# A change to a kernel

A Trainium2 kernel in raw Bass. Each change is traced through the code before it is run; then its result is given, and at the end why.

## The inputs

From the reference program:

~~~python
kernel_name = 'mk_seq_preln_d1_jaxref_r4_e9fa6a'
~~~

The reference program's inputs, by name, type and shape:

~~~text
L0_attn_x: float32 [2, 2048, 256]
L0_attn_Wq: float32 [256, 256]
L0_attn_bq: float32 [256]
L0_attn_Wk: float32 [256, 256]
L0_attn_bk: float32 [256]
L0_attn_Wv: float32 [256, 256]
L0_attn_bv: float32 [256]
L0_attn_Wo: float32 [256, 256]
L0_attn_bo: float32 [256]
L0_ffn_rW1: float32 [256, 512]
L0_ffn_rb1: float32 [512]
L0_ffn_rW2: float32 [512, 4]
L0_ffn_rb2: float32 [4]
L0_ffn_We1: float32 [4, 256, 1024]
L0_ffn_be1: float32 [4, 1024]
L0_ffn_We2: float32 [4, 1024, 256]
L0_ffn_be2: float32 [4, 256]
~~~

## The kernel

This version passes the check below. Parts that the changes do not touch are left out, as marked.

~~~python
from contextlib import ExitStack
import numpy as np
import concourse.bass as bass
from concourse import mybir
F32 = mybir.dt.float32
F32R = mybir.dt.float32r
BF16 = mybir.dt.bfloat16
ALU = mybir.AluOpType
ACT = mybir.ActivationFunctionType
AXIS = mybir.AxisListType
P = 128
BATCH, SEQ, DIM = 2, 2048, 256
HEADS = 16
HD = DIM // HEADS
TOKENS = BATCH * SEQ
TILES = TOKENS // P
BT = 4
BLOCK = BT * P
BLOCKS = TOKENS // BLOCK
BPS = SEQ // BLOCK
ST = SEQ // P
KD = DIM // P
NHEADS = BATCH * HEADS
EXPERTS, HIDDEN, RHID = 4, 1024, 512
MH = HIDDEN // P
MR = RHID // P
JUMP, LOCAL_STRENGTH, WINDOW, EPS = 0.6, 0.4, 3, 1e-10
LN_EPS = 1e-5
PIECES = 3
PIECE_RUNS = (3, 2, 1)
STACK = HD * sum(PIECE_RUNS)
STACK_DMAS = 2 * len(PIECE_RUNS)
SROWS = STACK + PIECES
WIN = P + 2 * WINDOW
BAND = BT * WIN + 2 * WINDOW
LOOK = 20
SHIFT_AT = 13
QUAD = 32
GATE_STEPS = 13
def ds(start, size):
    return bass.ds(start, size)
def twice(engine, pairs, body):
    with engine.Fori(0, pairs - 1) as i:
        body(i, False)
    body(pairs - 1, True)
# ... lines 46 to 52 left out
def load_stack(sp, dram, q_stack, k_stack, n, signal):
    row = 0
    for j, run in enumerate(PIECE_RUNS):
        span = slice(row, row + run * HD)
        sp.dma_start(q_stack[span, :], dram["qk_pieces"][0, ds(n, 1), :, 0:run, :].squeeze(0)
                     .rearrange("d c t -> c d t")).then_inc(signal, 16)
        sp.dma_start(k_stack[span, :], dram["qk_pieces"][1, ds(n, 1), :, j:j + 1, :].squeeze(0)
                     .rearrange("d c t -> c d t").broadcast_to([run, HD, SEQ])).then_inc(signal, 16)
        row += run * HD
def project(nc, ctx, dram, keep):
    def sb(name, shape, dt=F32):
        return ctx.enter_context(nc.sbuf_tensor(name, shape, dt))
    def sem(name):
        return ctx.enter_context(nc.semaphore(name))
    x_sb, v_sb, ident, max_q, max_k = (keep[n] for n in ("x", "v", "ident", "max_q0", "max_k0"))
    w = {n: sb(f"w_{n}", [P, KD, DIM]) for n in "qkv"}
    bias_qk = sb("bias_qk", [P, 2, KD])
    bias_v = sb("bias_v", [P, DIM])
    half = sb("half", [P, BT])
    stats = [sb(f"stats{u}", [P, BT, 6]) for u in range(2)]
    mv = [sb(f"mv{u}", [P, BT, 2]) for u in range(2)]
    var = [sb(f"var{u}", [P, BT]) for u in range(2)]
    rstd = [sb(f"rstd{u}", [P, BT]) for u in range(2)]
    xn = [sb(f"xn{u}", [P, BT, DIM]) for u in range(2)]
    xnT = [sb(f"xnT{u}", [P, KD, BLOCK]) for u in range(2)]
    pieces = [sb(f"pieces{u}", [P, 2, KD, PIECES, BLOCK], BF16) for u in range(2)]
    rest = [sb(f"rest{m}", [P, BLOCK]) for m in range(KD)]
    psum = ctx.enter_context(nc.psum_tensor("psum_project", [P, 8, BLOCK], F32))
    ps_t = psum[:, 0:2, :]
    ps_v = [psum[:, 2, :], psum[:, 3, :]]
    ps_qk = [psum[:, 4 + j, :] for j in range(2 * KD)]
    QK = 2 * KD
    VB = 2
    ident_in, weights_in, biases_in, pool_set = sem("ident_in"), sem("weights_in"), sem("biases_in"), sem("pool_set")
    v_w_in = sem("v_w_in")
    x_in = [sem(f"x_in{u}") for u in range(2)]
    stats_done, mv_done, var_ready, rstd_ready = sem("stats_done"), sem("mv_done"), sem("var_ready"), sem("rstd_ready")
    xn_ready, t_ready, xnT_ready = sem("xn_ready"), sem("t_ready"), sem("xnT_ready")
    v_ready, v_read = sem("v_ready"), sem("v_read")
    qk_ready, piece1, qk_read, piece2, piece3 = (sem(n) for n in (
        "qk_ready", "piece1", "qk_read", "piece2", "piece3"))
    stored = [sem(f"stored{u}") for u in range(2)]
    first_stack = sem("first_stack")
    pairs = BLOCKS // 2
    def peeled(engine, body):
        body(0, True, False)
        with engine.Fori(1, pairs - 1) as i:
            body(i, False, False)
        body(pairs - 1, False, True)
    block = ctx.enter_context(nc.Block())
    @block.sync
    def _(sp):
        def load_x(n, u):
            sp.dma_start(x_sb[:, ds(n * BT, BT), :],
                         dram["x"].rearrange("(n p) f -> p n f", p=P)[:, ds(n * BT, BT), :]).then_inc(x_in[u], 16)
        def load_w(n, signal):
            sp.dma_start(w[n][:], dram[f"w{n}T"].rearrange("(k p) n -> p k n", p=P)).then_inc(signal, 16)
        load_x(0, 0)
        sp.dma_start(ident[:], dram["ident"]).then_inc(ident_in, 16)
        load_w("q", weights_in)
        load_x(1, 1)
        load_w("k", weights_in)
        for dst, src in ((bias_qk[:, 0, :], dram["bq"]), (bias_qk[:, 1, :], dram["bk"]),
                         (bias_v[:], dram["bv"].rearrange("(o f) -> o f", o=1).partition_broadcast(P)),
                         (keep["jump"][:], dram["jump"])):
            sp.dma_start(dst, src).then_inc(biases_in, 16)
        load_w("v", v_w_in)
        with sp.Fori(1, pairs) as i:
            for u in range(2):
                sp.wait_ge(x_in[u], 16 * i)
                load_x(2 * i + u, u)
        for seq in range(BATCH):
            with sp.Fori(seq * BPS // 2, (seq + 1) * BPS // 2) as i:
                for u in range(2):
                    n = 2 * i + u
                    for qk in range(2):
                        for m in range(KD):
                            sp.wait_ge(piece3, QK * n + 2 * qk + m + 1)
                            head = seq * HEADS + m * (HEADS // KD)
                            dst = dram["qk_pieces"][qk, head:head + HEADS // KD, :, :, ds((n % BPS) * BLOCK, BLOCK)]
                            sp.dma_start(dst.rearrange("h d c t -> (h d) c t"), pieces[u][:, qk, m, :, :]).then_inc(stored[u], 16)
            for u in range(2):
                sp.wait_ge(stored[u], 16 * QK * (seq + 1) * BPS // 2)
            if seq == 0:
                load_stack(sp, dram, max_q, max_k, 0, first_stack)
        sp.wait_ge(first_stack, 16 * STACK_DMAS)
    @block.gpsimd
    def _(pool):
        nc.gpsimd.memset(half[:], -0.5).then_inc(pool_set, 1)
        nc.gpsimd.memset(v_sb[:, :, 0, :], 0.0).then_inc(pool_set, 1)
        nc.gpsimd.memset(v_sb[:, :, ST + 1, :], 0.0).then_inc(pool_set, 1)
        pool.wait_ge(pool_set, 3)
        with pool.Fori(0, pairs) as i:
            for u in range(2):
                pool.wait_ge(var_ready, 2 * i + u + 1)
                nc.gpsimd.tensor_tensor(rstd[u][:], var[u][:], half[:], ALU.pow).then_inc(rstd_ready, 1)
    @block.vector
    def _(dve):
        count = dve.alloc_register("project_count")
        def normalise(i, u):
            n = 2 * i + u
            wait_apart(dve, count, x_in[u], 16 * (i + 1), pool_set, 1)
            for t in range(BT):
                last = nc.vector.bn_stats(stats[u][:, t, :], x_sb[:, ds(n * BT + t, 1), :].squeeze(1))
            last.then_inc(stats_done, 1)
            wait_apart(dve, count, stats_done, n + 1, pool_set, 1)
            for t in range(BT):
                last = nc.vector.bn_aggr(mv[u][:, t, :], stats[u][:, t, :])
            last.then_inc(mv_done, 1)
            dve.wait_ge(mv_done, n + 1)
            nc.vector.tensor_scalar_add(var[u][:], mv[u][:, :, 1], LN_EPS).then_inc(var_ready, 1)
            dve.wait_ge(rstd_ready, n + 1)
            if not (isinstance(n, int) and n < 2):
                dve.wait_ge(t_ready, n - 1)
            for t in range(BT):
                last = nc.vector.tensor_scalar(xn[u][:, t, :], x_sb[:, ds(n * BT + t, 1), :].squeeze(1),
                                               mv[u][:, t, 0:1], rstd[u][:, t:t + 1], ALU.subtract, ALU.mult)
            last.then_inc(xn_ready, 1)
        def take_v(n):
            head = (n // BPS) * HEADS
            for vb in range(VB):
                dve.wait_ge(v_ready, VB * n + vb + 1)
                for t in range(2):
                    kt = 1 + (n % BPS) * BT + 2 * vb + t
                    last = nc.vector.tensor_tensor(
                        v_sb[:, ds(head, HEADS), ds(kt, 1), :].squeeze(2),
                        ps_v[vb][:, t * DIM:(t + 1) * DIM].rearrange("p (h d) -> p h d", d=HD),
                        bias_v[:].rearrange("p (h d) -> p h d", d=HD), ALU.add)
                last.then_inc(v_read, 1)
        def split_qk(n, u):
            for qk in range(2):
                for m in range(KD):
                    j = 2 * qk + m
                    if not (isinstance(n, int) and n == 0 and qk == 0):
                        dve.wait_ge(piece3, QK * n + j - KD + 1)
                    dve.wait_ge(piece1, QK * n + j + 1)
                    nc.vector.scalar_tensor_tensor(rest[m][:], ps_qk[j], bias_qk[:, qk, m:m + 1],
                                                   pieces[u][:, qk, m, 0, :], ALU.add, ALU.subtract
                                                   ).then_inc(qk_read, 1)
                for m in range(KD):
                    dve.wait_ge(qk_read, QK * n + 2 * qk + m + 1)
                    nc.vector.tensor_copy(pieces[u][:, qk, m, 1, :], rest[m][:]).then_inc(piece2, 1)
                for m in range(KD):
                    dve.wait_ge(piece2, QK * n + 2 * qk + m + 1)
                    nc.vector.tensor_tensor(pieces[u][:, qk, m, 2, :], rest[m][:], pieces[u][:, qk, m, 1, :],
                                            ALU.subtract).then_inc(piece3, 1)
        dve.wait_ge(pool_set, 1)
        for u in range(2):
            normalise(0, u)
        def body(i, first, last):
            for u in range(2):
                n = 2 * i + u
                if first and u == 0:
                    dve.wait_ge(biases_in, 16 * 4)
                if not last:
                    normalise(i + 1, u)
                split_qk(n, u)
                take_v(n)
        peeled(dve, body)
    @block.scalar
    def _(act):
        def copy_T(n, u):
            act.wait_ge(t_ready, n + 1)
            nc.scalar.activation(xnT[u][:], ps_t, ACT.Copy).then_inc(xnT_ready, 1)
        copy_T(0, 0)
        act.wait_ge(biases_in, 16 * 4)
        def body(i, first, last):
            for u in range(2):
                n = 2 * i + u
                if not (last and u):
                    copy_T(n + 1, 1 - u)
                if not first:
                    act.wait_ge(stored[u], 16 * QK * i)
                for qk in range(2):
                    for m in range(KD):
                        act.wait_ge(qk_ready, QK * n + 2 * qk + m + 1)
                        nc.scalar.activation(pieces[u][:, qk, m, 0, :], ps_qk[2 * qk + m], ACT.Identity,
                                             bias=bias_qk[:, qk, m:m + 1]).then_inc(piece1, 1)
        peeled(act, body)
    @block.tensor
    def _(pe):
        def transposes(n, u):
            pe.wait_ge(xn_ready, n + 1)
            if not (isinstance(n, int) and n == 0):
                pe.wait_ge(xnT_ready, n)
            for k in range(KD):
                for t in range(BT):
                    last = nc.tensor.transpose(ps_t[:, k, t * P:(t + 1) * P],
                                               xn[u][:, t, k * P:(k + 1) * P], ident[:])
            last.then_inc(t_ready, 1)
        pe.wait_ge(ident_in, 16)
        transposes(0, 0)
        pe.wait_ge(weights_in, 16 * 2)
        def body(i, first, last):
            for u in range(2):
                n = 2 * i + u
                if not (last and u):
                    transposes(n + 1, 1 - u)
                pe.wait_ge(xnT_ready, n + 1)
                for qk in range(2):
                    for m in range(KD):
                        j = 2 * qk + m
                        if not (first and u == 0):
                            pe.wait_ge(qk_read, QK * (n - 1) + j + 1)
                        for k in range(KD):
                            done = nc.tensor.matmul(ps_qk[j], w["qk"[qk]][:, k, m * P:(m + 1) * P], xnT[u][:, k, :],
                                                    start=k == 0, stop=k == KD - 1)
                        done.then_inc(qk_ready, 1)
                if first and u == 0:
                    pe.wait_ge(v_w_in, 16)
                for vb in range(VB):
                    if not (first and u == 0):
                        pe.wait_ge(v_read, VB * (n - 1) + vb + 1)
                    for t in range(2):
                        for k in range(KD):
                            done = nc.tensor.matmul(ps_v[vb][:, t * DIM:(t + 1) * DIM],
                                                    xnT[u][:, k, (2 * vb + t) * P:(2 * vb + t + 1) * P],
                                                    w["v"][:, k, :], start=k == 0, stop=k == KD - 1)
                    done.then_inc(v_ready, 1)
        peeled(pe, body)
def attend(nc, ctx, dram, keep):
    def sb(name, shape, dt=F32):
        return ctx.enter_context(nc.sbuf_tensor(name, shape, dt))
    def sem(name):
        return ctx.enter_context(nc.semaphore(name))
    x_sb, v_sb, o_sb, ident, ident16 = (keep[n] for n in ("x", "v", "o", "ident", "ident16"))
    max_q = [keep["max_q0"], sb("max_q1", [STACK, SEQ], BF16)]
    max_k = [keep["max_k0"], sb("max_k1", [STACK, SEQ], BF16)]
    score_q = [sb(f"score_q{u}", [SROWS, SEQ], BF16) for u in range(2)]
    score_k = [sb(f"score_k{u}", [SROWS, SEQ], BF16) for u in range(2)]
    w_o, w_r1_hi, w_r1_lo, w_r2, b_r1 = (keep[n] for n in ("w_o", "w_r1_hi", "w_r1_lo", "w_r2", "b_r1"))
    w_r1 = sb("w_r1", [P, KD, RHID])
    bias_o = sb("bias_o", [P, DIM])
    v_ones = [sb(f"v_ones{u}", [P, ST, QUAD]) for u in range(2)]
    probs = [sb(f"probs{c}", [P, SEQ]) for c in range(2)]
    heads_sb = sb("heads_sb", [P, BLOCK])
    heads_tok = sb("heads_tok", [P, BLOCK])
    part_max = sb("part_max", [P, ST, 2])
    neg_max = sb("neg_max", [P, ST])
    shift = sb("shift", [P, PIECES, ST], BF16)
    shift_rest = sb("shift_rest", [P, ST])
    shift_row = sb("shift_row", [PIECES * ST, P], BF16)
    inv_sum = sb("inv_sum", [P, ST])
    psum = ctx.enter_context(nc.psum_tensor("psum_attend", [P, 8, BLOCK], F32))
    ps_s = [psum[:, c, :] for c in range(3)]
    ps_o = psum[:, 3, :]
    ps_m = [psum[:, 4:6, :], psum[:, 6:8, :]]
    ps_tr = psum[:, 7, :]
    ps_shift = ps_tr[0:PIECES * ST, 0:P // 2].bitcast(BF16)
    CH = BPS
    ones_set = sem("ones_set")
    route_in, route_split = sem("route_in"), sem("route_split")
    max_in = [sem(f"max_in{u}") for u in range(2)]
    score_in = [sem(f"score_in{u}") for u in range(2)]
    shift_in = [sem(f"shift_in{u}") for u in range(2)]
    v_in = sem("v_in")
    m_ready, m_read = sem("m_ready"), sem("m_read")
    shift_step, shift_ready = sem("shift_step"), sem("shift_ready")
    shift_tr, shift_copied = sem("shift_tr"), sem("shift_copied")
    s_ready, exp_done = sem("s_ready"), sem("exp_done")
    pv_done = sem("pv_done")
    o_copied = sem("o_copied")
    o_tr, tok_copied = sem("o_tr"), sem("tok_copied")
    inv_ready = sem("inv_ready")
    tok_used = sem("tok_used")
    pairs = NHEADS // 2
    PV_OPEN = 2
    POOL_SET = 6
    block = ctx.enter_context(nc.Block())
    @block.sync
    def _(sp):
        def load_shift(m, u):
            sp.wait_ge(shift_copied, m + 1)
            for c in range(PIECES):
                sp.dma_start(score_q[u][STACK + c:STACK + c + 1, :].rearrange("o (t q) -> o t q", q=P),
                             shift_row[c * ST:(c + 1) * ST, :]).then_inc(shift_in[u], 16)
        load_stack(sp, dram, score_q[0], score_k[0], 0, score_in[0])
        load_stack(sp, dram, max_q[1], max_k[1], 1, max_in[1])
        load_stack(sp, dram, score_q[1], score_k[1], 1, score_in[1])
        for dst, src in ((w_o[:], dram["woT"].rearrange("(k p) n -> p k n", p=P)),
                         (w_r1[:], dram["rW1"].rearrange("(k p) n -> p k n", p=P)),
                         (w_r2[:], dram["rW2"].rearrange("(k p) n -> p k n", p=P)),
                         (b_r1[:], dram["rb1"]),
                         (bias_o[:], dram["bo"].rearrange("(o f) -> o f", o=1).partition_broadcast(P))):
            sp.dma_start(dst, src).then_inc(route_in, 16)
        load_shift(0, 0)
        def body(i, last):
            for u in range(2):
                n = 2 * i + u
                if not last:
                    sp.wait_ge(m_ready, 2 * ST * (n + 1))
                    load_stack(sp, dram, max_q[u], max_k[u], n + 2, max_in[u])
                if not (last and u):
                    load_shift(n + 1, 1 - u)
                if not last:
                    sp.wait_ge(s_ready, CH * ST * (n + 1))
                    load_stack(sp, dram, score_q[u], score_k[u], n + 2, score_in[u])
        twice(sp, pairs, body)
    @block.gpsimd
    def _(pool):
        for u in range(2):
            nc.gpsimd.memset(v_ones[u][:], 1.0).then_inc(ones_set, 1)
            pool.wait_ge(ones_set, 2 * u + 1)
            nc.gpsimd.memset(score_k[u][STACK:SROWS, :], 1.0).then_inc(ones_set, 1)
            pool.wait_ge(ones_set, 2 * u + 2)
        nc.gpsimd.tensor_copy(ident16[:], ident[:]).then_inc(ones_set, 1)
        pool.wait_ge(ones_set, 5)
        nc.gpsimd.memset(heads_sb[:], 1.0).then_inc(o_copied, 1)
        pool.wait_ge(o_copied, 1)
        def stage(n, u):
            nc.gpsimd.tensor_copy(v_ones[u][:, :, 0:HD], v_sb[:, ds(n, 1), 1:ST + 1, :].squeeze(1)
                                  ).then_inc(v_in, 1)
        stage(0, 0)
        pool.wait_ge(v_in, 1)
        stage(1, 1)
        pool.wait_ge(route_in, 16 * 5)
        nc.gpsimd.tensor_copy(w_r1_hi[:], w_r1[:]).then_inc(route_split, 1)
        pool.wait_ge(route_split, 1)
        nc.gpsimd.tensor_tensor(w_r1_lo[:], w_r1[:], w_r1_hi[:].bitcast(F32), ALU.subtract).then_inc(route_split, 1)
        pool.wait_ge(route_split, 2)
        nc.gpsimd.tensor_tensor(x_sb[:], x_sb[:], bias_o[:].unsqueeze(1).broadcast_to([P, TILES, DIM]),
                                ALU.add).then_inc(route_split, 1)
        pool.wait_ge(route_split, 3)
        with pool.Fori(0, pairs - 1) as i:
            for u in range(2):
                n = 2 * i + u
                pool.wait_ge(pv_done, ST * (n + 1) + PV_OPEN)
                pool.wait_ge(v_in, n + 2)
                stage(n + 2, u)
    @block.vector
    def _(dve):
        def maxima(g, t):
            for p in range(2):
                dve.wait_ge(m_ready, 2 * g + p + 1)
                nc.vector.tensor_reduce(part_max[:, t, p:p + 1], ps_m[p].rearrange("q b f -> q (b f)"),
                                        axis=AXIS.X, op=ALU.max).then_inc(m_read, 1)
# ... lines 389 to 405 left out
        def normalise(n):
            tok = heads_tok[:].rearrange("p (c b e) -> p c b e", c=BT, b=BPS)
            inv = inv_sum[:].rearrange("p (c b) -> p c b", c=BT)
            dve.wait_ge(tok_copied, n + 1)
            nc.vector.reciprocal(inv, tok[:, :, :, HD]).then_inc(inv_ready, 1)
            dve.wait_ge(inv_ready, n + 1)
            out = o_sb[:, ds(n, 1), :, :].squeeze(1).rearrange("p (b c) d -> p c b d", c=BT)
            nc.vector.tensor_tensor(out, tok[:, :, :, 0:HD], inv.unsqueeze(3).broadcast_to([P, BT, BPS, HD]),
                                    ALU.mult).then_inc(tok_used, 1)
# ... lines 415 to 419 left out
        def body(i, last):
            for u in range(2):
                n = 2 * i + u
                for kb in range(ST):
                    ahead = kb + LOOK - ST
                    if not (last and u + ahead // ST > 0):
                        maxima(ST * (n + 1) + ahead, ahead % ST)
                    if kb == 1:
                        normalise(n)
                    if ahead == ST - 1 and not (last and u):
                        split_shift(n + 1)
        twice(dve, pairs, body)
        normalise(NHEADS)
    @block.scalar
    def _(act):
        act.sem_inc(pv_done, PV_OPEN)
        act.sem_inc(tok_used, 1)
        def exp(n, kb, c):
            j = CH * kb + c
            if c == 0:
                act.wait_ge(pv_done, ST * n + kb - 1 + PV_OPEN)
            act.wait_ge(s_ready, CH * ST * n + j + 1)
            nc.scalar.activation(probs[kb % 2][:, c * BLOCK:(c + 1) * BLOCK], ps_s[j % 3], ACT.Exp,
                                 scale=float(HD) ** -0.5).then_inc(exp_done, 1)
        def copy_shift(m):
            act.wait_ge(shift_tr, m + 1)
            nc.scalar.activation(shift_row[:], ps_shift, ACT.Copy).then_inc(shift_copied, 1)
        def copy_tok(n):
            act.wait_ge(tok_used, n + 1)
            act.wait_ge(o_tr, n + 1)
            nc.scalar.activation(heads_tok[:], ps_tr, ACT.Copy).then_inc(tok_copied, 1)
        copy_shift(0)
        for c in range(CH):
            exp(0, 0, c)
        def body(i, last):
            for u in range(2):
                n = 2 * i + u
                for kb in range(1, ST):
                    for c in range(CH):
                        if c == CH - 1 and kb == 1:
                            copy_tok(n)
                        if c == CH - 1 and kb == SHIFT_AT + 1 and not (last and u):
                            act.wait_ge(shift_in[u], 16 * PIECES * (i + 1))
                            copy_shift(n + 1)
                        exp(n, kb, c)
                if not (last and u):
                    for c in range(CH):
                        exp(n + 1, 0, c)
                act.wait_ge(o_tr, n + 1)
                act.wait_ge(pv_done, ST * (n + 1) + PV_OPEN)
                nc.scalar.activation(heads_sb[:], ps_o, ACT.Copy).then_inc(o_copied, 1)
        twice(act, pairs, body)
        copy_tok(NHEADS)
    @block.tensor
    def _(pe):
        count = pe.alloc_register("attend_count")
        def maxima(g, t, u, p):
            if not isinstance(g, int) or g > 0:
                pe.wait_ge(m_read, 2 * g + p - 1)
            for j in range(2):
                c = 2 * p + j
                last = nc.tensor.matmul(ps_m[p][:, j, :], max_q[u][:, t * P:(t + 1) * P],
                                        max_k[u][:, c * BLOCK:(c + 1) * BLOCK], start=True, stop=True)
            last.then_inc(m_ready, 1)
        def scores(n, kb, u, c):
# ... lines 485 to 487 left out
            if not isinstance(used, int) or used > 0:
                pe.wait_ge(exp_done, used)
            nc.tensor.matmul(ps_s[j % 3], score_k[u][:, kb * P:(kb + 1) * P],
                             score_q[u][:, c * BLOCK:(c + 1) * BLOCK], start=True, stop=True).then_inc(s_ready, 1)
        def values(n, kb, u):
            pe.wait_ge(exp_done, CH * (ST * n + kb + 1))
            if kb == 0:
                pe.wait_ge(o_copied, n + 1)
            for j in range(BPS):
                last = nc.tensor.matmul(ps_o[QUAD * j:QUAD * (j + 1), :], v_ones[u][:, kb, :],
                                        probs[kb % 2][:, j * BLOCK:(j + 1) * BLOCK],
                                        start=kb == 0, stop=kb == ST - 1)
            last.then_inc(pv_done, 1)
        def transpose_shift(m):
            wait_apart(pe, count, shift_ready, m + 1, ones_set, POOL_SET - 1)
            nc.tensor.transpose(ps_shift, shift[:].rearrange("p c t -> p (c t)"), ident16[:]).then_inc(shift_tr, 1)
        def transpose_heads(n):
            pe.wait_ge(o_copied, n + 1)
            for c in range(BT):
                last = nc.tensor.transpose(ps_tr[:, c * P:(c + 1) * P], heads_sb[:, c * P:(c + 1) * P], ident[:])
            last.then_inc(o_tr, 1)
        for t in range(ST):
            for p in range(2):
                maxima(t, t, 0, p)
        pe.wait_ge(ones_set, POOL_SET - 1)
        pe.wait_ge(max_in[1], 16 * STACK_DMAS)
        for t in range(LOOK - ST):
            for p in range(2):
                if (t, p) == (1, 1):
                    pe.wait_ge(m_read, 2 * (ST + 1))
                    transpose_shift(0)
                    pe.wait_ge(shift_copied, 1)
                maxima(ST + t, t, 1, p)
        pe.wait_ge(score_in[0], 16 * STACK_DMAS)
        pe.wait_ge(shift_in[0], 16 * PIECES)
        for c in range(CH):
            scores(0, 0, 0, c)
        def body(i, last):
            for u in range(2):
                n = 2 * i + u
                pe.wait_ge(v_in, n + 1)
                for kb in range(ST):
                    ahead = kb + LOOK - ST
                    g, mu = ST * (n + 1) + ahead, (u + 1 + ahead // ST) % 2
                    more_maxima = not (last and u + ahead // ST > 0)
                    more_scores = not (last and u == 1 and kb == ST - 1)
                    nxt = (n, kb + 1, u) if kb < ST - 1 else (n + 1, 0, 1 - u)
                    if ahead == ST and more_maxima:
                        pe.wait_ge(max_in[mu], 16 * STACK_DMAS * (i + 1 + u))
                    if kb == ST - 1 and more_scores:
                        pe.wait_ge(score_in[1 - u], 16 * STACK_DMAS * (i + 1 + u))
                        pe.wait_ge(shift_in[1 - u], 16 * PIECES * (i + 1 + u))
                    if more_scores:
                        scores(*nxt, 0)
                    if more_maxima:
                        maxima(g, ahead % ST, mu, 0)
                    if more_scores:
                        for c in range(1, CH):
                            scores(*nxt, c)
                    transposes = kb == 0 or (kb == SHIFT_AT and not (last and u))
                    if transposes:
                        pe.wait_ge(m_read, 2 * g if more_maxima else 2 * ST * NHEADS)
                        if kb == 0:
                            transpose_heads(n)
                        else:
                            transpose_shift(n + 1)
                        values(n, kb, u)
                    if more_maxima:
                        if kb == 0:
                            pe.wait_ge(tok_copied, n + 1)
                        if kb == SHIFT_AT:
                            pe.wait_ge(shift_copied, n + 2)
                        maxima(g, ahead % ST, mu, 1)
                    if not transposes:
                        values(n, kb, u)
        twice(pe, pairs, body)
        pe.wait_ge(tok_copied, NHEADS)
        transpose_heads(NHEADS)
def route(nc, ctx, dram, keep):
    def sb(name, shape, dt=F32):
        return ctx.enter_context(nc.sbuf_tensor(name, shape, dt))
    def sem(name):
        return ctx.enter_context(nc.semaphore(name))
    x_sb, v_sb, o_sb, ident, jump = (keep[n] for n in ("x", "v", "o", "ident", "jump"))
# ... lines 572 to 586 left out
    psum = ctx.enter_context(nc.psum_tensor("psum_route", [P, 8, BLOCK], F32))
    ps_a = [psum[:, 0, :], psum[:, 1, :]]
    ps_w = psum[:, 2:4, :]
    ps_t = psum[:, 4:6, :]
# ... lines 591 to 608 left out
    def at_end(i, ahead):
        return isinstance(i, int) and i + ahead >= BLOCKS
    def at_start(i):
        return isinstance(i, int) and i == 0
    @block.sync
    def _(sp):
        sp.dma_start(band[:], dram["band"][0]).then_inc(band_in, 16)
        with sp.Fori(1, BLOCKS) as i:
            sp.wait_ge(a_ready[KD - 1], i)
            sp.dma_start(band[:], dram["band"][ds(i % BPS, 1)].squeeze(0)).then_inc(band_in, 16)
    @block.gpsimd
    def _(pool):
        nc.gpsimd.memset(half[:], -0.5).then_inc(half_set, 1)
        pool.wait_ge(half_set, 1)
        with pool.Fori(0, BLOCKS) as i:
            pool.wait_ge(var_ready, i + 1)
            nc.gpsimd.tensor_tensor(rstd[:], var[:], half[:], ALU.pow).then_inc(rstd_ready, 1)
    @block.scalar
    def _(act):
        def stage(i):
            heads, kt = (i // BPS) * HEADS, (i % BPS) * BT
            if not at_start(i):
                act.wait_ge(a_ready[KD - 1], i)
            def tiles(src, at, n):
                return src[:, ds(heads, HEADS), ds(at, n), :].rearrange("p h t d -> p t h d")
            def to(dst):
                return dst[:].rearrange("p t (h d) -> p t h d", d=HD)
            nc.scalar.activation(to(o_st), tiles(o_sb[:, 1:NHEADS + 1], kt, BT), ACT.Copy)
            nc.scalar.activation(to(v_st), tiles(v_sb, kt + 1, BT), ACT.Copy)
            for p0, p1, at in ((0, 64, kt + BT + 1), (64, 96, kt + BT + 1), (96, P, kt)):
                last = nc.scalar.activation(v_halo[p0:p1, :].rearrange("p (h d) -> p h d", d=HD),
                                            v_sb[p0:p1, ds(heads, HEADS), ds(at, 1), :].squeeze(2), ACT.Copy)
            last.then_inc(staged, 1)
        def copy_heads(i):
            for m in range(KD):
                act.wait_ge(a_ready[m], i + 1)
                if m == 0 and not at_start(i):
                    act.wait_ge(o_ready, i)
                nc.scalar.activation(attnT[:, m, :], ps_a[m], ACT.Copy).then_inc(a_copied[m], 1)
        def copy_hi(i):
            act.wait_ge(t_ready, i + 1)
            nc.scalar.activation(xT_hi[:, :, ds(i * BLOCK, BLOCK)], ps_t, ACT.Copy).then_inc(hi_ready, 1)
        def step(i):
            for m in range(MR):
                act.wait_ge(r_ready[m], i + 1)
                nc.scalar.activation(rh[:, m, :], ps_r[m % 2], ACT.Gelu, bias=b_r1[:, m:m + 1]
                                     ).then_inc(rh_ready[m], 1)
            if not at_end(i, 1):
                copy_hi(i + 1)
            act.wait_ge(lg_ready, i + 1)
            nc.scalar.activation(logitsT[:], ps_r[0], ACT.Copy).then_inc(lg_copied, 1)
            if not at_end(i, 3):
                stage(i + 3)
                copy_heads(i + 3)
        for i in range(3):
            stage(i)
            copy_heads(i)
            if i == 1:
                copy_hi(0)
        steps(act, step, 3)
    @block.vector
    def _(dve):
        count = dve.alloc_register("route_count")
        dve.wait_ge(half_set, 1)
        def read_logits(i):
            dve.wait_ge(lg_tr, i + 1)
            nc.vector.tensor_reduce(logits[:, ds(i * BT, BT), :],
                                    ps_r[1].rearrange("p (c j e) -> p c e j", c=BT, j=MR)[:, :, 0:EXPERTS, :],
                                    axis=AXIS.X, op=ALU.add).then_inc(lg_read, 1)
        def normalise(i):
            tiles = ds(i * BT, BT)
            dve.wait_ge(o_ready, i + 1)
            nc.vector.tensor_tensor(x_sb[:, tiles, :].rearrange("p t f -> p (t f)"),
                                    ps_w.rearrange("p b f -> p (b f)"),
                                    x_sb[:, tiles, :].rearrange("p t f -> p (t f)"), ALU.add).then_inc(residual, 1)
            wait_apart(dve, count, residual, i + 1, half_set, 1)
            for t in range(BT):
                last = nc.vector.bn_stats(stats[:, t, :], x_sb[:, ds(i * BT + t, 1), :].squeeze(1))
            last.then_inc(stat_step, 1)
            wait_apart(dve, count, stat_step, 2 * i + 1, half_set, 1)
            for t in range(BT):
                last = nc.vector.bn_aggr(mv[:, t, :], stats[:, t, :])
            last.then_inc(stat_step, 1)
            dve.wait_ge(stat_step, 2 * i + 2)
            nc.vector.tensor_scalar_add(var[:], mv[:, :, 1], LN_EPS).then_inc(var_ready, 1)
            if not at_start(i) and not (isinstance(i, int) and i == 1):
                read_logits(i - 2)
            dve.wait_ge(rstd_ready, i + 1)
            if not at_start(i):
                dve.wait_ge(t_ready, i)
            for t in range(BT):
                last = nc.vector.tensor_scalar(xn[:, t, :], x_sb[:, ds(i * BT + t, 1), :].squeeze(1),
                                               mv[:, t, 0:1], rstd[:, t:t + 1], ALU.subtract, ALU.mult)
            last.then_inc(xn_ready, 1)
        def step(i):
            cols = ds(i * BLOCK, BLOCK)
            dve.wait_ge(hi_ready, i + 1)
            nc.vector.tensor_tensor(xT_lo[:, :, cols], ps_t, xT_hi[:, :, cols].bitcast(F32), ALU.subtract
                                    ).then_inc(lo_ready, 1)
            if not at_end(i, 1):
                normalise(i + 1)
        normalise(0)
        steps(dve, step, 1)
        for i in range(BLOCKS - 2, BLOCKS):
            read_logits(i)
    @block.tensor
    def _(pe):
        def heads(i):
            pe.wait_ge(band_in, 16 * (i + 1))
            pe.wait_ge(staged, i + 1)
# ... lines 719 to 799 left out
def experts(nc, ctx, dram, keep):
    def sb(name, shape, dt=F32):
        return ctx.enter_context(nc.sbuf_tensor(name, shape, dt))
    def sem(name):
        return ctx.enter_context(nc.semaphore(name))
    LAG, PS_H, H, HALVES, Y = 2, 4, 2, 4, 2
# ... lines 806 to 813 left out
    before = sb("before", [P, 2, EXPERTS, EXPERTS])
# ... lines 815 to 823 left out
    psum = ctx.enter_context(nc.psum_tensor("psum_experts", [P, 8, BLOCK], F32))
# ... lines 825 to 848 left out
    def _(sp):
        def all_partitions(name, pattern):
            return dram[name].rearrange(pattern, o=1).partition_broadcast(P)
        we1 = [dram["We1"][e].rearrange("(k p) n -> p k n", p=P) for e in range(EXPERTS)]
        we2 = [dram["We2"][e].rearrange("(k p) n -> p k n", p=P) for e in range(EXPERTS)]
        for c, s in enumerate(cols):
            sp.dma_start(raw1[:, :, s], we1[0][:, :, s]).then_inc(part_in[c], 16)
            if c == 0:
                sp.dma_start(b_r2[:], all_partitions("rb2", "(o e) -> o e")).then_inc(logits_in, 16)
                sp.dma_start(b1[:], dram["be1"]).then_inc(const_in, 16)
        sp.dma_start(before[:], all_partitions("before", "(o c) e j -> o c e j")).then_inc(const_in, 16)
        for c, s in enumerate(rows):
            sp.dma_start(raw2[:, s, :], we2[0][:, s, :]).then_inc(part_in[CUT1 + c], 16)
        sp.dma_start(b2[:], all_partitions("be2", "(o e) f -> o e f")).then_inc(const_in, 16)
        for e in range(1, EXPERTS):
            if e == 1:
                sp.wait_ge(part_lo, CUT1 + CUT2)
            else:
                sp.wait_ge(lo_set, 2 * (e - 1))
            sp.dma_start(raw1[:], we1[e]).then_inc(raw_in, 16)
            sp.dma_start(raw2[:], we2[e]).then_inc(raw_in, 16)
        with sp.Fori(0, BLOCKS) as b:
            sp.wait_ge(acc_done, (EXPERTS - 1) * BLOCKS + b + 1)
            sp.dma_start(dram["out"].rearrange("(n p) f -> p n f", p=P)[:, ds(b * BT, BT), :],
                         x_sb[:, ds(b * BT, BT), :]).then_inc(out_stored, 16)
        sp.wait_ge(out_stored, 16 * BLOCKS)
    @block.gpsimd
    def _(pool):
        for e in range(1, EXPERTS):
            pool.wait_ge(raw_in, 32 * e)
            if e >= 2:
                pool.wait_ge(h_used, MH * BLOCKS * (e - 1) + HALVES)
            for n, (raw, w) in enumerate(((raw1, w1), (raw2, w2))):
                nc.gpsimd.tensor_copy(w[e % 2][0][:], raw[:]).then_inc(hi_set, 1)
                pool.wait_ge(hi_set, 2 * (e - 1) + n + 1)
                nc.gpsimd.tensor_tensor(w[e % 2][1][:], raw[:], w[e % 2][0][:].bitcast(F32), ALU.subtract
                                        ).then_inc(lo_set, 1)
                pool.wait_ge(lo_set, 2 * (e - 1) + n + 1)
    @block.scalar
    def _(act):
        act.sem_inc(lo_ready, H)
        def hi(c):
            raw, w_hi, w_lo = parts[c]
            act.wait_ge(part_in[c], 16)
            nc.scalar.activation(w_hi, raw, ACT.Copy).then_inc(part_hi, 1)
        act.wait_ge(shifted, 1)
        nc.scalar.activation(prob[:], prob[:], ACT.Exp).then_inc(exp_ready, 1)
        for c in range(CUT1 + CUT2):
            hi(c)
        act.wait_ge(const_in, 16 * 3)
        act.wait_ge(gate_step, GATE_STEPS)
        for e in range(EXPERTS):
            with act.Fori(0, BLOCKS) as b:
                for m in range(MH):
                    s = MH * (e * BLOCKS + b) + m
                    act.wait_ge(lo_ready, s + 1)
                    act.wait_ge(h_ready, s + 1)
                    nc.scalar.activation(h[m % H][:], ps_h[m % PS_H], ACT.Gelu, bias=b1[:, e, m:m + 1]
                                         ).then_inc(gelu_done, 1)
    @block.vector
    def _(dve):
        done = [0]
        def gate_op(instruction):
            instruction.then_inc(gate_step, 1)
            done[0] += 1
            dve.wait_ge(gate_step, done[0])
        def lo(c):
            raw, w_hi, w_lo = parts[c]
            dve.wait_ge(part_hi, c + 1)
            nc.vector.tensor_tensor(w_lo, raw, w_hi.bitcast(F32), ALU.subtract).then_inc(part_lo, 1)
# ... lines 919 to 953 left out
        def accumulate(e, b, u):
            n = e * BLOCKS + b
            if e > 0:
                dve.wait_ge(acc_done, n - BLOCKS + 1)
            for t in range(BT):
                acc, g = x_sb[:, ds(b * BT + t, 1), :].squeeze(1), gate[:, ds(b * BT + t, 1), e]
                if t == 0:
                    dve.wait_ge(y_ready, n + 1)
                elif t == 2:
                    dve.wait_ge(h_used, MH * (n + 1) + HALVES)
                nc.vector.scalar_tensor_tensor(acc, ps_y[u][t], g, acc, ALU.mult, ALU.add).then_inc(y_read, 1)
            for t in range(BT):
                acc, g = x_sb[:, ds(b * BT + t, 1), :].squeeze(1), gate[:, ds(b * BT + t, 1), e]
# ... lines 967 to 972 left out
            def body(i, last):
                for u in range(2):
                    b = 2 * i + u
                    n = e * BLOCKS + b
                    for m in range(LAG, MH):
                        halves(n, m)
                    if not (last and u and e == EXPERTS - 1):
                        for m in range(LAG):
                            halves(n + 1, m)
                    accumulate(e, b, u)
# ... lines 983 to 1017 left out
            def body(i, last):
                for u in range(2):
                    b = 2 * i + u
                    ends = last and u == 1
                    for m in range(MH):
                        if m < MH - LAG:
                            hidden(e, b, m + LAG)
                        elif not ends:
                            hidden(e, b + 1, m + LAG - MH)
                        elif e < EXPERTS - 1:
                            if m == MH - LAG:
                                pe.wait_ge(lo_set, 2 * (e + 1))
                            hidden(e + 1, 0, m + LAG - MH)
                        output(e, b, u, m)
# ... lines 1032 to 1034 left out
def program(nc, dram):
    with ExitStack() as whole:
        def sb(name, shape, dt=F32):
            return whole.enter_context(nc.sbuf_tensor(name, shape, dt))
        keep = {
            "x": sb("x_sb", [P, TILES, DIM]), "ident": sb("ident_sb", [P, P]), "jump": sb("jump_sb", [P, P]),
            "ident16": sb("ident16", [P, P], BF16), "logits": sb("logits", [P, TILES, EXPERTS]),
        }
        dram["qk_pieces"] = nc.dram_tensor("qk_pieces", (2, NHEADS, HD, PIECES, SEQ), BF16, kind="Internal").ap()
        with ExitStack() as tokens:
            keep["v"] = tokens.enter_context(nc.sbuf_tensor("v_sb", [P, NHEADS, ST + 2, HD], F32))
            keep["o"] = tokens.enter_context(nc.sbuf_tensor("o_sb", [P, NHEADS + 1, ST, HD], F32))
            keep["w_o"] = tokens.enter_context(nc.sbuf_tensor("w_o", [P, KD, DIM], F32))
            for n in ("w_r1_hi", "w_r1_lo"):
                keep[n] = tokens.enter_context(nc.sbuf_tensor(n, [P, KD, RHID], F32R))
            keep["w_r2"] = tokens.enter_context(nc.sbuf_tensor("w_r2", [P, MR, QUAD], F32))
            keep["b_r1"] = tokens.enter_context(nc.sbuf_tensor("b_r1", [P, MR], F32))
            with ExitStack() as heads:
                for n in ("max_q0", "max_k0"):
                    keep[n] = heads.enter_context(nc.sbuf_tensor(n, [STACK, SEQ], BF16))
                for stage in (project, attend):
                    with ExitStack() as ctx:
                        stage(nc, ctx, dram, keep)
            for n in ("xT_hi", "xT_lo"):
                keep[n] = whole.enter_context(nc.sbuf_tensor(n, [P, KD, TOKENS], F32R, side="right"))
            with ExitStack() as ctx:
                route(nc, ctx, dram, keep)
        with ExitStack() as ctx:
            experts(nc, ctx, dram, keep)
def local_band():
    q, t = np.arange(SEQ)[:, None], np.arange(SEQ)[None, :]
# ... lines 1066 to 1069 left out
    padded[P:-P, P:-P] = k
    band = np.zeros((BPS, P, BAND), np.float32)
    for j in range(BPS):
        start = P + j * BLOCK
        for t in range(BT):
# ... lines 1075 to 1081 left out
def kernel(**inputs):
# ... lines 1083 to 1090 left out
    def columns(v):
        return v.reshape(-1, P).T
# ... lines 1093 to 1103 left out
    dram = {n: nc.dram_tensor(f"in_{n}", v.shape, mybir.dt.from_np(v.dtype), kind="ExternalInput").ap()
            for n, v in arrays.items()}
    dram["out"] = nc.dram_tensor("out", (TOKENS, DIM), F32, kind="ExternalOutput").ap()
# ... lines 1107 to 1110 left out
~~~

## The check

Each version is built for the chip and then run in the instruction-level simulator with its race detector on. The run must end, and the outputs must be finite and agree with the reference within bounds. A version can fail by a data race, a semaphore race, a deadlock, NaN or inf, wrong values, a read of memory that it has not written, or a refusal by the build. The simulator fills memory that was never written with NaN and refuses most reads of bytes that still belong to an earlier tile.

## Change 1, to the kernel above

~~~diff
--- before.py
+++ after.py
@@ -65,30 +65,25 @@
     def sem(name):
         return ctx.enter_context(nc.semaphore(name))
     x_sb, v_sb, ident, max_q, max_k = (keep[n] for n in ("x", "v", "ident", "max_q0", "max_k0"))
-    w = {n: sb(f"w_{n}", [P, KD, DIM]) for n in "qkv"}
+    w = {"q": sb("w_q", [P, KD, DIM]), "k": sb("w_k", [P, KD, DIM]), "v": keep["w_v"]}
+    bias_v, xnT = keep["bias_v"], keep["xnT"]
     bias_qk = sb("bias_qk", [P, 2, KD])
-    bias_v = sb("bias_v", [P, DIM])
     half = sb("half", [P, BT])
     stats = [sb(f"stats{u}", [P, BT, 6]) for u in range(2)]
     mv = [sb(f"mv{u}", [P, BT, 2]) for u in range(2)]
     var = [sb(f"var{u}", [P, BT]) for u in range(2)]
     rstd = [sb(f"rstd{u}", [P, BT]) for u in range(2)]
     xn = [sb(f"xn{u}", [P, BT, DIM]) for u in range(2)]
-    xnT = [sb(f"xnT{u}", [P, KD, BLOCK]) for u in range(2)]
     pieces = [sb(f"pieces{u}", [P, 2, KD, PIECES, BLOCK], BF16) for u in range(2)]
     rest = [sb(f"rest{m}", [P, BLOCK]) for m in range(KD)]
     psum = ctx.enter_context(nc.psum_tensor("psum_project", [P, 8, BLOCK], F32))
     ps_t = psum[:, 0:2, :]
-    ps_v = [psum[:, 2, :], psum[:, 3, :]]
     ps_qk = [psum[:, 4 + j, :] for j in range(2 * KD)]
     QK = 2 * KD
-    VB = 2
     ident_in, weights_in, biases_in, pool_set = sem("ident_in"), sem("weights_in"), sem("biases_in"), sem("pool_set")
-    v_w_in = sem("v_w_in")
     x_in = [sem(f"x_in{u}") for u in range(2)]
     stats_done, mv_done, var_ready, rstd_ready = sem("stats_done"), sem("mv_done"), sem("var_ready"), sem("rstd_ready")
     xn_ready, t_ready, xnT_ready = sem("xn_ready"), sem("t_ready"), sem("xnT_ready")
-    v_ready, v_read = sem("v_ready"), sem("v_read")
     qk_ready, piece1, qk_read, piece2, piece3 = (sem(n) for n in (
         "qk_ready", "piece1", "qk_read", "piece2", "piece3"))
     stored = [sem(f"stored{u}") for u in range(2)]
@@ -116,7 +111,7 @@
                          (bias_v[:], dram["bv"].rearrange("(o f) -> o f", o=1).partition_broadcast(P)),
                          (keep["jump"][:], dram["jump"])):
             sp.dma_start(dst, src).then_inc(biases_in, 16)
-        load_w("v", v_w_in)
+        load_w("v", biases_in)
         with sp.Fori(1, pairs) as i:
             for u in range(2):
                 sp.wait_ge(x_in[u], 16 * i)
@@ -168,17 +163,6 @@
                 last = nc.vector.tensor_scalar(xn[u][:, t, :], x_sb[:, ds(n * BT + t, 1), :].squeeze(1),
                                                mv[u][:, t, 0:1], rstd[u][:, t:t + 1], ALU.subtract, ALU.mult)
             last.then_inc(xn_ready, 1)
-        def take_v(n):
-            head = (n // BPS) * HEADS
-            for vb in range(VB):
-                dve.wait_ge(v_ready, VB * n + vb + 1)
-                for t in range(2):
-                    kt = 1 + (n % BPS) * BT + 2 * vb + t
-                    last = nc.vector.tensor_tensor(
-                        v_sb[:, ds(head, HEADS), ds(kt, 1), :].squeeze(2),
-                        ps_v[vb][:, t * DIM:(t + 1) * DIM].rearrange("p (h d) -> p h d", d=HD),
-                        bias_v[:].rearrange("p (h d) -> p h d", d=HD), ALU.add)
-                last.then_inc(v_read, 1)
         def split_qk(n, u):
             for qk in range(2):
                 for m in range(KD):
@@ -203,24 +187,23 @@
             for u in range(2):
                 n = 2 * i + u
                 if first and u == 0:
-                    dve.wait_ge(biases_in, 16 * 4)
+                    dve.wait_ge(biases_in, 16 * 5)
                 if not last:
                     normalise(i + 1, u)
                 split_qk(n, u)
-                take_v(n)
         peeled(dve, body)
     @block.scalar
     def _(act):
-        def copy_T(n, u):
+        def copy_T(n):
             act.wait_ge(t_ready, n + 1)
-            nc.scalar.activation(xnT[u][:], ps_t, ACT.Copy).then_inc(xnT_ready, 1)
-        copy_T(0, 0)
-        act.wait_ge(biases_in, 16 * 4)
+            nc.scalar.activation(xnT[:, ds(n, 1), :, :].squeeze(1), ps_t, ACT.Copy).then_inc(xnT_ready, 1)
+        copy_T(0)
+        act.wait_ge(biases_in, 16 * 5)
         def body(i, first, last):
             for u in range(2):
                 n = 2 * i + u
                 if not (last and u):
-                    copy_T(n + 1, 1 - u)
+                    copy_T(n + 1)
                 if not first:
                     act.wait_ge(stored[u], 16 * QK * i)
                 for qk in range(2):
@@ -255,20 +238,10 @@
                         if not (first and u == 0):
                             pe.wait_ge(qk_read, QK * (n - 1) + j + 1)
                         for k in range(KD):
-                            done = nc.tensor.matmul(ps_qk[j], w["qk"[qk]][:, k, m * P:(m + 1) * P], xnT[u][:, k, :],
+                            done = nc.tensor.matmul(ps_qk[j], w["qk"[qk]][:, k, m * P:(m + 1) * P],
+                                                    xnT[:, ds(n, 1), k, :].squeeze(1),
                                                     start=k == 0, stop=k == KD - 1)
                         done.then_inc(qk_ready, 1)
-                if first and u == 0:
-                    pe.wait_ge(v_w_in, 16)
-                for vb in range(VB):
-                    if not (first and u == 0):
-                        pe.wait_ge(v_read, VB * (n - 1) + vb + 1)
-                    for t in range(2):
-                        for k in range(KD):
-                            done = nc.tensor.matmul(ps_v[vb][:, t * DIM:(t + 1) * DIM],
-                                                    xnT[u][:, k, (2 * vb + t) * P:(2 * vb + t + 1) * P],
-                                                    w["v"][:, k, :], start=k == 0, stop=k == KD - 1)
-                    done.then_inc(v_ready, 1)
         peeled(pe, body)
 def attend(nc, ctx, dram, keep):
     def sb(name, shape, dt=F32):
@@ -281,6 +254,7 @@
     score_q = [sb(f"score_q{u}", [SROWS, SEQ], BF16) for u in range(2)]
     score_k = [sb(f"score_k{u}", [SROWS, SEQ], BF16) for u in range(2)]
     w_o, w_r1_hi, w_r1_lo, w_r2, b_r1 = (keep[n] for n in ("w_o", "w_r1_hi", "w_r1_lo", "w_r2", "b_r1"))
+    w_v, bias_v, xnT = keep["w_v"], keep["bias_v"], keep["xnT"]
     w_r1 = sb("w_r1", [P, KD, RHID])
     bias_o = sb("bias_o", [P, DIM])
     v_ones = [sb(f"v_ones{u}", [P, ST, QUAD]) for u in range(2)]
@@ -301,6 +275,7 @@
     ps_shift = ps_tr[0:PIECES * ST, 0:P // 2].bitcast(BF16)
     CH = BPS
     ones_set = sem("ones_set")
+    v_ready, v_copied, v_biased = sem("v_ready"), sem("v_copied"), sem("v_biased")
     route_in, route_split = sem("route_in"), sem("route_split")
     max_in = [sem(f"max_in{u}") for u in range(2)]
     score_in = [sem(f"score_in{u}") for u in range(2)]
@@ -318,6 +293,10 @@
     pairs = NHEADS // 2
     PV_OPEN = 2
     POOL_SET = 6
+    VB = 2
+    def v_tiles(b, vb):
+        return v_sb[:, ds((b // BPS) * HEADS, HEADS), ds(1 + (b % BPS) * BT + 2 * vb, 2), :].rearrange(
+            "p h t d -> p t h d")
     block = ctx.enter_context(nc.Block())
     @block.sync
     def _(sp):
@@ -362,9 +341,21 @@
         def stage(n, u):
             nc.gpsimd.tensor_copy(v_ones[u][:, :, 0:HD], v_sb[:, ds(n, 1), 1:ST + 1, :].squeeze(1)
                                   ).then_inc(v_in, 1)
+        def add_bias(b):
+            for vb in range(VB):
+                pool.wait_ge(v_copied, VB * b + vb + 1)
+                nc.gpsimd.tensor_tensor(v_tiles(b, vb), v_tiles(b, vb),
+                                        bias_v[:].rearrange("p (o h d) -> p o h d", o=1, d=HD)
+                                        .broadcast_to([P, 2, HEADS, HD]), ALU.add).then_inc(v_biased, 1)
+        with pool.Fori(0, BPS) as b:
+            add_bias(b)
+        pool.wait_ge(v_biased, VB * BPS)
         stage(0, 0)
         pool.wait_ge(v_in, 1)
         stage(1, 1)
+        with pool.Fori(BPS, BLOCKS) as b:
+            add_bias(b)
+        pool.wait_ge(v_biased, VB * BLOCKS)
         pool.wait_ge(route_in, 16 * 5)
         nc.gpsimd.tensor_copy(w_r1_hi[:], w_r1[:]).then_inc(route_split, 1)
         pool.wait_ge(route_split, 1)
@@ -448,6 +439,11 @@
             act.wait_ge(tok_used, n + 1)
             act.wait_ge(o_tr, n + 1)
             nc.scalar.activation(heads_tok[:], ps_tr, ACT.Copy).then_inc(tok_copied, 1)
+        with act.Fori(0, BLOCKS) as b:
+            for vb in range(VB):
+                act.wait_ge(v_ready, VB * b + vb + 1)
+                nc.scalar.activation(v_tiles(b, vb), ps_s[vb].rearrange("p (t h d) -> p t h d", t=2, d=HD), ACT.Copy
+                                     ).then_inc(v_copied, 1)
         copy_shift(0)
         for c in range(CH):
             exp(0, 0, c)
@@ -506,18 +502,32 @@
             for c in range(BT):
                 last = nc.tensor.transpose(ps_tr[:, c * P:(c + 1) * P], heads_sb[:, c * P:(c + 1) * P], ident[:])
             last.then_inc(o_tr, 1)
-        for t in range(ST):
+        def project_v(r, t):
+            b, vb = r // VB, r % VB
+            if t == 0 and r >= VB:
+                pe.wait_ge(v_copied, r - VB + 1)
+            toks = slice((2 * vb + t) * P, (2 * vb + t + 1) * P)
+            for k in range(KD):
+                last = nc.tensor.matmul(ps_s[vb][:, t * DIM:(t + 1) * DIM], xnT[:, b, k, toks], w_v[:, k, :],
+                                        start=k == 0, stop=k == KD - 1)
+            if t == 1:
+                last.then_inc(v_ready, 1)
+        banks = VB * BLOCKS
+        for t in range(LOOK):
+            if t == ST:
+                pe.wait_ge(ones_set, POOL_SET - 1)
+                pe.wait_ge(max_in[1], 16 * STACK_DMAS)
+            r = t * banks // LOOK
+            new_bank = (t + 1) * banks // LOOK > r
             for p in range(2):
-                maxima(t, t, 0, p)
-        pe.wait_ge(ones_set, POOL_SET - 1)
-        pe.wait_ge(max_in[1], 16 * STACK_DMAS)
-        for t in range(LOOK - ST):
-            for p in range(2):
-                if (t, p) == (1, 1):
+                if (t, p) == (ST + 1, 1):
                     pe.wait_ge(m_read, 2 * (ST + 1))
                     transpose_shift(0)
                     pe.wait_ge(shift_copied, 1)
-                maxima(ST + t, t, 1, p)
+                maxima(t, t % ST, t // ST, p)
+                if new_bank:
+                    project_v(r, p)
+        pe.wait_ge(v_copied, banks)
         pe.wait_ge(score_in[0], 16 * STACK_DMAS)
         pe.wait_ge(shift_in[0], 16 * PIECES)
         for c in range(CH):
@@ -1052,6 +1062,9 @@
             with ExitStack() as heads:
                 for n in ("max_q0", "max_k0"):
                     keep[n] = heads.enter_context(nc.sbuf_tensor(n, [STACK, SEQ], BF16))
+                keep["w_v"] = heads.enter_context(nc.sbuf_tensor("w_v", [P, KD, DIM], F32))
+                keep["bias_v"] = heads.enter_context(nc.sbuf_tensor("bias_v", [P, DIM], F32))
+                keep["xnT"] = keep["o"][:, 1:NHEADS + 1].rearrange("p (b k h) t d -> p b k (h t d)", b=BLOCKS, k=KD)
                 for stage in (project, attend):
                     with ExitStack() as ctx:
                         stage(nc, ctx, dram, keep)
~~~

### Trace

1. Hunks in order.
   - `project` setup: `w["v"]`, `bias_v` and `xnT` come from `keep`; `ps_v`, `VB`, `v_w_in`, `v_ready` and `v_read` go.
   - Sync: the v weight load now counts on `biases_in` (five DMAs).
   - Vector: `take_v` and its call go; the wait becomes 16 * 5.
   - Scalar: `copy_T(n)` writes slot n of `xnT`; the wait becomes 16 * 5.
   - Tensor: qk matmuls read `xnT[:, ds(n, 1), k, :]`; the v matmuls go.
   - `attend` setup: three semaphores, `VB`, `v_tiles`.
   - Pool: `add_bias` over blocks 0..3 before the stages, 4..7 after.
   - Scalar: a loop of 8 blocks times 2 copies `ps_s[vb]` to `v_sb`, ahead of `copy_shift(0)`.
   - Tensor: `project_v` is interleaved with 20 trips of maxima; `transpose_shift(0)` sits at t = ST + 1, p = 1.
   - `program`: `w_v` and `bias_v` are allocated in `heads`; `xnT` is a view of `o_sb[:, 1:33]`.

2. Does the view fit? `o_sb` slots 1..32 hold 32 * 16 * 16 = 8192 floats per partition. With b = 8 and k = 2, h is 2, so the last dim is 2 * 16 * 16 = 512 = BLOCK, and 8 * 2 * 512 = 8192. Slot n is written once by `copy_T(n)`, first trip n = 0, last n = 7, so no slot is reused in `project`. The qk matmuls of block n follow `pe.wait_ge(xnT_ready, n + 1)`. The shapes and order agree.

3. Does dropping the v work leave orphan waits in `project`? `v_ready`, `v_read` and `v_w_in` have no remaining use there. `biases_in` receives 4 + 1 DMAs, total 80; vector and scalar both wait for 80, the full total, so no partial count is read. `bias_v` and `w_v` are read only in `attend`, after those DMAs were waited for. Nothing is stranded.

4. Space grows in `attend` by w_v 2048 and bias_v 1024 bytes per partition. Its large tensors (x 32768, v 36864, o 33792, stacks 8192 + 8192 + 16384, probs 16384, and the rest) come to about 182 KB, well under the roughly 208 KiB usable.

5. Can `o_sb` be overwritten while `xnT` is still read? The vector engine's `normalise(n)` writes slot n of `o_sb`; slot 0 lies outside the view. Slot 1 needs `tok_copied` at 2, which follows values of head 0, which follow the scores, and these come after `pe.wait_ge(v_copied, banks)`. All projection reads would be finished by then.

6. Which banks are projected at which t? `banks` = 16, `r = t * 16 // 20`, `new_bank` is true when the next quotient is larger.
   - t = 0: r = 0, next 0, no bank.
   - t = 1: r = 0, next 1, bank 0.
   - t = 2: r = 1; t = 3: r = 2; t = 4: r = 3.
   - t = 5: r = 4, next 4, none. t = 6: r = 4, next 5, bank 4.
   - t = 16: 256 // 20 = 12, next 13, bank 12.
   - t = 17: 272 // 20 = 13, next 14, bank 13.
   - t = 18: r = 14; t = 19: r = 15, next 16.
   Every r from 0 to 15 appears once.

7. Is the PSUM reuse ordered? `project_v(r, 0)` for r >= 2 waits `v_copied >= r - 1`. For r = 2 that is 1, the copy of r = 0 out of bank 0. For r = 15 it is 14, the copy of r = 13 out of bank 1. The scalar copy r runs after `v_ready >= r + 1`, which is incremented by the last matmul of the bank's second half. The two halves' groups are consecutive, each completed before the other starts; the PSUM page of the Trainium skill says `first_mm` clears bits, not data, so the first half's sums survive. No conflict between scalar reads and tensor writes of one bank.

8. Are the new pool operands sound? `add_bias` reads and writes SBUF only, with `v_tiles` [P, 2, 16, 16] and a broadcast bias of the same shape. It waits `v_copied >= 2b + vb + 1`. `stage(0, 0)` waits `v_biased >= 8`, covering all tiles of the first sequence; later heads wait for 16. The halo tiles 0 and 17 are untouched. This closes.

9. Can the scalar engine reach `copy_shift(0)` when the tensor engine needs it? The scalar stream is now
   `with act.Fori(0, BLOCKS) as b:` ... `act.wait_ge(v_ready, VB * b + vb + 1)`, and then `copy_shift(0)`.
   The last trip waits for `v_ready >= 16`. The tensor stream at t = 17, p = 1 has, before any further projection:
   `pe.wait_ge(m_read, 2 * (ST + 1))`, `transpose_shift(0)`, `pe.wait_ge(shift_copied, 1)`.
   At that point banks 0..12 are finished, so `v_ready` = 13. Bank 13 has only its p = 0 half issued at t = 17; its `v_ready` increment belongs to `project_v(13, 1)`, which comes after this wait in the same trip. Banks 14 and 15 are at t = 18 and 19.
   The scalar engine finishes copy r = 12 (b = 6, vb = 0) and then waits at b = 6, vb = 1 for `v_ready >= 14`.

10. Can anything else break the cycle? `shift_copied` is incremented in the printed code only by `copy_shift`, on the scalar engine. `v_ready` is incremented only by `project_v`. The vector lines left out, `split_shift` among them, cannot be inspected, but `load_shift(m)` waits `shift_copied >= m + 1` as the count of scalar copies, so an extra increment there would not fit. Before the change `copy_shift(0)` was the first scalar operation needing a tensor result, so its wait was met. Now the tensor engine waits for shift_copied 1, the scalar engine for v_ready 14, and neither can advance. Sync's `load_shift(0, 0)` and pool's second `add_bias` loop stall behind them: at b = 6, vb = 1 pool needs `v_copied` 14.

11. Does something fail earlier? m_read of 34 is reachable: maxima for g = 0..16 are issued and the vector engine reduces them independently of scalar. The transpose into bank 7 follows the reads of both halves of g = 16. The steps before t = 17 showed no race, uninitialised read or illegal operand.

12. Weighing: the only fault found is the cycle in step 9. It depends on program order within two engines and on counts, so it is met on every schedule, with 13 of 16 banks projected. The forecast is a hang in `attend` before the first score.

Verdict before the run: it deadlocks (chance of passing: 2 in 100).

### Result

The version deadlocked.

~~~text
DeadlockException: Deadlock detected!
simulate(): machine quiescent with 10 timeline(s) still parked — deadlock:
  Core 0: ACT waits for PE, PE waits for ACT.
  The program has branches, so an instruction said to be still to come may never run.
  Core 0: ACT is stuck at I-10961 (FusedRegOps, just before kernel.py:445): v_ready (Sem122) is 13 and must be >= 14. PE I-3153 (Matmult, kernel.py:511) would add 1, but comes 4 instructions after I-3149, where PE is stuck; 2 more instructions would add to it.
  Core 0: PE is stuck at I-3149 (EventSemaphore, just before kernel.py:477): shift_copied (Sem139) is 0 and must be >= 1. ACT I-2006 (Activation, kernel.py:437) would add 1, but comes 4 instructions after I-10961, where ACT is stuck; 3 more instructions would add to it.
  Core 0: SP is stuck at I-1065 (DMACopy, kernel.py:306): shift_copied (Sem139) is 0 and must be >= 1. ACT I-2006 (Activation, kernel.py:437) would add 1, but comes 4 instructions after I-10961, where ACT is stuck; 3 more instructions would add to it.
  Core 0: DVE is stuck at I-1395 (TensorReduce, kernel.py:378): m_ready (Sem134) is 35 and must be >= 36. PE I-3151 (Matmult, kernel.py:477) w
~~~

## Trying a fix

Step 9 found this cycle: ACT's `v_ready` at 13, needing 14, is its copy of bank 13; PE's `shift_copied` at 0, needing 1, is the wait after `transpose_shift(0)`. SP and DVE only follow. ACT must take `copy_shift(0)` where PE reaches it, after 13 banks.

~~~diff
--- before.py
+++ after.py
@@ -440,10 +440,11 @@
             act.wait_ge(o_tr, n + 1)
             nc.scalar.activation(heads_tok[:], ps_tr, ACT.Copy).then_inc(tok_copied, 1)
-        with act.Fori(0, BLOCKS) as b:
-            for vb in range(VB):
-                act.wait_ge(v_ready, VB * b + vb + 1)
-                nc.scalar.activation(v_tiles(b, vb), ps_s[vb].rearrange("p (t h d) -> p t h d", t=2, d=HD), ACT.Copy
-                                     ).then_inc(v_copied, 1)
-        copy_shift(0)
+        for r in range(VB * BLOCKS):
+            if r == (ST + 1) * VB * BLOCKS // LOOK:
+                copy_shift(0)
+            b, vb = r // VB, r % VB
+            act.wait_ge(v_ready, r + 1)
+            nc.scalar.activation(v_tiles(b, vb), ps_s[vb].rearrange("p (t h d) -> p t h d", t=2, d=HD), ACT.Copy
+                                 ).then_inc(v_copied, 1)
         for c in range(CH):
             exp(0, 0, c)
~~~

The formula gives 17 * 16 // 20 = 13, so ACT copies banks 0 to 12, then the shift, then 13 to 15. Before its shift wait PE needs at most 12 copies, for `project_v(13, 0)`; afterwards it produces the rest. All 16 copies still precede the scores. The unrolled loop adds few instructions. The main risk is a fault in the attention stage that the hang hid, such as ordering around the `xnT` view. Chance of passing: 90 in 100.

The patched version passed the check.

The run confirms that the patch cures the cycle and leaves the values correct; the patched version was not run on a chip. It gives up only the rolled scalar loop: the projection stays spread over the maxima. The cause's "must take `copy_shift(0)` ... after 13 banks" is too strong. After 12 copies would also do, and so likely would `transpose_shift(0)` moved behind the loop, though that rests on left-out vector lines.

## Why change 1 failed

The deciding rule is that each engine passes its waits in program order, so crossed waits never clear. Before the change no scalar copy of v stood ahead of the shift's handshake, so nothing could cross it. The debugging page of the Trainium skill lists an unsatisfiable set of semaphore waits as a cause of hangs. A chip would therefore hang too, not run.

The trace in hindsight. The forecast of a deadlock was right, and step 9 decided it. Step 6's schedule recounts correctly.

Step 8 is false in "later heads wait for 16": `stage(1, 1)` handles head 1 and comes before `pool.wait_ge(v_biased, VB * BLOCKS)`. Of the waits on `v_biased` it follows only the one for 8, which suffices because head 1 lies in the first sequence. Only heads from 2 on follow the wait for 16.

Step 10 argues that the left-out vector lines add nothing to `shift_copied`. The message bears this out: it names one ACT instruction and counts 3 more, and the scalar stream as printed emits exactly four `copy_shift` instructions. Step 11 relied on left-out vector lines for the 34 reads. PE parked at the `shift_copied` wait, past the `m_read` wait of 34, settles that too. The patched version passed, so the cycle hid no second fault that the check finds.

To carry over. When work with its own handshake is interleaved into one engine's stream around an existing handshake, put both streams' waits side by side in issue order and count the signals sent before the older wait. The partner must not need more than that count before it answers. Count the other way too: the first engine must not need, before it sends its part of the older handshake, more signals than the partner sends before its own wait there.
